# A change to a kernel

A Trainium2 kernel in raw Bass. Each change is traced through the code before it is run; then its result is given, and at the end why.

## The inputs

The reference program's inputs, by name, type and shape:

~~~text
x: float32 [16, 128, 128]
ctx_1024: float32 [16, 77, 128]
g_xattn: float32 [1]
g_ffn: float32 [1]
L0_xattn_Wq: float32 [128, 128]
L0_xattn_Wk: float32 [128, 128]
L0_xattn_Wv: float32 [128, 128]
L0_xattn_gru_wih: float32 [384, 128]
L0_xattn_gru_whh: float32 [384, 128]
L0_xattn_gru_bih: float32 [384]
L0_xattn_gru_bhh: float32 [384]
L0_xattn_slot_norm_w: float32 [128]
L0_xattn_input_norm_w: float32 [128]
L0_ffn_Wg: float32 [128, 8]
L0_ffn_W_in: float32 [8, 128, 512]
L0_ffn_W_out: float32 [8, 256, 128]
~~~

## The kernel

This version passes the check below. Parts that the changes do not touch are left out, as marked.

~~~python
from contextlib import ExitStack
import concourse.bass as bass
from concourse import mybir
F32 = mybir.dt.float32
F32R = mybir.dt.float32r
BF16 = mybir.dt.bfloat16
I32 = mybir.dt.int32
ALU = mybir.AluOpType
ACT = mybir.ActivationFunctionType
AX = mybir.AxisListType
P = 128
D = 128
K = 128
NUM_ITERS = 3
LN_EPS = 1e-5
RMS_EPS = 1e-6
ATTN_EPS = 1e-6
SCALE = D ** -0.5
GB = 4
GN = GB * K
TOPK = 2
def flamingo_block(nc, x, ctx_in, g_xattn, g_ffn, Wq, Wk, Wv, wih, whh, bih, bhh, slot_w, input_w, Wg, W_in, W_out,
                   out):
    B, _, _ = x.shape
    M = ctx_in.shape[1]
    E = Wg.shape[1]
    F = W_out.shape[1]
    G = B // GB
    NS = G * NUM_ITERS
    CAP = -(-TOPK * B * K * 5 // (4 * E))
    CH = CAP // P
    WIN = 2 * CAP
    PAY = 8
    ROW = D + PAY
    TOK1, PR, RK, EX1 = D, D + 1, D + 3, D + 5
    T = B * K
    FC = F // P
    NA = 3
    HALF = [(0, NA), (NA, CH)]
    NCT = [6, 5, 5]
    CT0 = [0, 6, 11]
    FAR = 1.0e5
    assert CAP % P == 0 and K == P and D == P and sum(NCT) == B
    with ExitStack() as st:
        def sb(name, shape, dt=F32):
            return st.enter_context(nc.sbuf_tensor(name, shape, dt))
        def sem(name):
            return st.enter_context(nc.semaphore(name))
        shares = nc.dram_tensor("shares", [TOPK * T, D], F32, kind="Internal").ap()
        windows = nc.dram_tensor("windows", [E * WIN, ROW], F32, kind="Internal").ap()
# ... lines 51 to 129 left out
        before = sb("before", [P, G + 1, TOPK * E], BF16)
# ... lines 131 to 162 left out
        bank = [st.enter_context(nc.psum_tensor(f"bank{i}", [P, 512], F32)) for i in range(8)]
        score_ps, turn_ps = bank[0], bank[1]
        hr_ps, hz_ps, hn_ps, xn_ps = bank[4:8]
        def rank_ps(g):
            return bank[3 if g else 0][:, 0:GB * TOPK * E]
        def upd_ps(j):
            return bank[2 + j // 2][:, (j % 2) * 256:(j % 2) * 256 + D + 1]
        names = ("ld_rows ld_wqk ld_wv ld_whh ld_wih ld_wg ld_g consts ident_ok pre_mm pre_act pre_dve cols_ok "
                 "csq_ok csum_ok cms_ok rstdc_ok st0_ok mv0_ok ve0_ok rs0_ok sq0_ok sqe_ok rstd_ready slots0_ok "
                 "hcols_ok biases_ok tg_ok vones_ok "
                 "upd_done upd_out updT_done updT_out state_turned stats_sum sms_ready scores_done scores_out "
                 "scoresT_done nmaxraw_ok nmax_ready exp_done zinv_ok probs_ready asum_ok ainv_ok hn_done hn_out "
                 "r_gate z_gate n_gate r_done z_done rhn_ok narg_ready cand_ready diff_ok gdiff_ok state_ready "
                 "x1_ready st1_ok mv1_ok ve1_ok rs1_ok rows_ready lg_done logit_ok centre_ok wgc_ok std0_ok xw_ok nmr_ok ft earg_ok ex_ok "
# ... lines 177 to 179 left out
        S = {n: sem(n) for n in names}
# ... lines 181 to 189 left out
        FIRST = 7
        def taken(i):
            return S["pre_" + jobs[i][3]], sum(j[3] == jobs[i][3] for j in jobs[:i + 1])
        def job(what, part):
            return [j[:2] for j in jobs].index((what, part))
        UNITS = 2 * FC
        LINKS = 9
        def later(e, first=2):
            return not isinstance(e, int) or e >= first
        def load_shares(eng, g):
            for k, dst in enumerate((slots0, x_tok)):
                r0 = k * T + g * GN
                eng.dma_start(dst[:, g * GB:(g + 1) * GB, :], shares[r0:r0 + GN, :].rearrange("(b p) d -> p b d", p=P))\
                    .then_inc(ld_share[g], 16)
        def store_out(eng, g):
            eng.wait_ge(S["out_ready"], g + 1)
            eng.dma_start(out[g * GB:(g + 1) * GB].rearrange("b p d -> p b d"),
                          x1[:, g * GB:(g + 1) * GB, :]).then_inc(S["stored"], 16)
        @block.sync
        def _(sp):
            def load_ctx(c):
                c0, n = CT0[c], NCT[c]
                sp.dma_start(ctx_tok[:, c0:c0 + n, :], ctx_in[c0:c0 + n].rearrange("b m d -> m b d"))\
                    .then_inc(ld_ctx[c], 16)
# ... lines 214 to 239 left out
            def read_window(e, h):
                first = sp.value_load(start[0:1, e:e + 1] if isinstance(e, int) else start[0:1, bass.ds(e, 1)],
                                      min_val=0, max_val=E * WIN - CAP)
                if later(e):
                    sp.wait_ge(S["winT_done"], e - 1)
                    sp.wait_ge(S["gate_ok"], e - 1)
                sp.dma_start(win[:, h].rearrange("p c r -> p (c r)"),
                             windows[bass.ds(first, CAP), :].rearrange("(p c) r -> p (c r)", c=CH))\
                    .then_inc(S[f"win_read{h}"], 16)
            def load_weights(e0, h, units0):
                e = e0 + h
                sp.wait_ge(S["unit_done"], units0 + (h - 1) * UNITS)
                sp.dma_start(win_w[:, h, :], W_in[bass.ds(e, 1)].rearrange("a d f -> d (a f)"))\
                    .then_inc(S[f"ld_win{h}"], 16)
                sp.wait_ge(S["outB_done"], e - 1)
                sp.dma_start(wout_w[:, h], W_out[bass.ds(e, 1)].rearrange("a (c p) h -> p (a c) h", p=P))\
                    .then_inc(S[f"ld_wout{h}"], 16)
# ... lines 257 to 272 left out
        def _(pool):
# ... lines 274 to 292 left out
            def power(dst, src, n, done):
                pool.tensor_tensor(dst, src, neg_half[0:dst.shape[0], 0:n], ALU.pow).then_inc(done, 1)
            def rstd_x(g):
                pool.wait_ge(S["ve0_ok"], g + 1)
                power(rs0[:, g * GB:(g + 1) * GB], ve0[:, g * GB:(g + 1) * GB], GB, S["rs0_ok"])
            def rstd_slots(g):
                pool.wait_ge(S["sqe_ok"], g + 1)
                power(rstd[:, g * GB:(g + 1) * GB], sq0[:, g * GB:(g + 1) * GB], GB, S["rstd_ready"])
            def rstd_ctx(g):
                c = slice(g * GB, (g + 1) * GB)
                pool.wait_ge(S["csum_ok"], g + 1)
                pool.tensor_scalar(cms[:, c], csum[:, c], 1.0 / D, RMS_EPS, ALU.mult, ALU.add)\
                    .then_inc(S["cms_ok"], 1)
                pool.wait_ge(S["cms_ok"], g + 1)
                power(rstd_c[:, c], cms[:, c], GB, S["rstdc_ok"])
            def split_state(g, before):
                state, hi, lo = (t[:, g * GB:(g + 1) * GB, :].rearrange("p b k -> p (b k)")
                                 for t in (slotsT, state_hi, state_lo))
                pool.tensor_tensor(hi, state, zeros[:, 0:GN], ALU.add).then_inc(S["hi_ok"], 1)
                pool.wait_ge(S["hi_ok"], before + 1)
                pool.tensor_tensor(lo, state, hi, ALU.subtract).then_inc(S["split_ok"], 1)
            def split_first(g):
                pool.wait_ge(*taken(job("slots0T", g)))
                split_state(g, g)
# ... lines 317 to 331 left out
            def step(s, g):
                c = slice((g - 2) % G * GB, (g - 2) % G * GB + GB)
                pool.wait_ge(S["sms_ready"], s - 1)
                power(rstd[:, c], sms[:], GB, S["rstd_ready"])
                pool.wait_ge(S["state_ready"], s - 1)
                split_state((g - 2) % G, s + (G - 2))
            with pool.Fori(2, NS - 2, G) as s0:
                for k in range(G):
                    step(s0 + k, (k + 2) % G)
# ... lines 341 to 343 left out
            def place(g):
                pool.wait_ge(S["dest_ok"], g + 1)
                if g == 0:
                    pool.wait_ge(S["zeroed"], 16 * E)
                for b in range(g * GB, (g + 1) * GB):
                    for k in range(TOPK):
                        pool.indirect_dma_start(windows, bass.IndirectOffsetOnAxis(dest[:, b, k:k + 1], 0),
                                                rows_sb[:, b, :], None, bounds_check=E * WIN - 1,
                                                oob_is_err=False).then_inc(S["scattered"], 16)
# ... lines 353 to 363 left out
        def _(act):
            def load_x(g):
                act.dma_start(x_tok[:, g * GB:(g + 1) * GB, :],
                              x[g * GB:(g + 1) * GB].rearrange("b p d -> p b d")).then_inc(ld_x[g], 16)
            load_x(0)
            for i, v in enumerate((bih, bhh)):
                act.dma_start(prow[3 * i:3 * i + 3, :], v.rearrange("(c p) -> c p", p=D)).then_inc(S["ld_rows"], 16)
            for g in range(1, G):
                load_x(g)
            act.wait_ge(S["consts"], 1)
            nc.scalar.activation(tg[:, 0:1], neg_half[:, 0:1], ACT.Exp).then_inc(S["tg_ok"], 1)
            def context_squares(g):
                for b in range(g * GB, (g + 1) * GB):
                    act.wait_ge(ld_ctx[0 if b < CT0[1] else 1 if b < CT0[2] else 2], 16)
                    last = nc.scalar.activation(csq[:, b, :], ctx_tok[:, b, :], ACT.Square,
                                                accum_out=csum[:, b:b + 1])
                last.then_inc(S["csum_ok"], 1)
            def take(i):
                what, part, bk, who = jobs[i]
                act.wait_ge(S["pre_mm"], i + 1)
                if what == "ctxT":
                    b0, n = CT0[part], NCT[part]
                    src, dst = bank[bk][:, 0:n * M], ctxT[:, b0:b0 + n, :].rearrange("p b m -> p (b m)")
                elif what == "slots0T":
                    src = bank[bk][:]
                    dst = slotsT[:, part * GB:(part + 1) * GB, :].rearrange("p b k -> p (b k)")
                else:
                    src, hi = bank[bk][:, 0:3 * D], {"whhT": whh_hi, "wihT": wih_hi}[what]
                    nc.scalar.activation(hi[:].rearrange("p c d -> p (c d)"), src, ACT.Copy)\
                        .then_inc(S["w_hi_ok"], 1)
                    return
                nc.scalar.activation(dst, src, ACT.Copy).then_inc(S["pre_act"], 1)
            context_squares(0)
            for i in (0, 2, 4, 5):
                take(i)
            context_squares(1)
            for i in (8, 9):
                take(i)
            def exps(s, g):
                par = g % 2
                act.wait_ge(S["nmax_ready"], s + 1)
                if not isinstance(s, int) or s >= 2:
                    act.wait_ge(S["upd_done"], s - 1)
                for j in range(GB):
                    b = g * GB + j
                    last = nc.scalar.activation(probs[:, par, j, :], turn_ps[0:M, j * K:(j + 1) * K], ACT.Exp,
                                                bias=nmax[:, j:j + 1], scale=rstd_c[:, b:b + 1],
                                                accum_out=zsum[:, j:j + 1])
                last.then_inc(S["exp_done"], 1)
            def stats(s):
                act.wait_ge(S["state_turned"], s - 1)
                act.wait_ge(S["sms_ready"], s - 2)
                for j in range(GB):
                    last = nc.scalar.activation(sjunk[:, j, :], turn_ps[:, j * D:(j + 1) * D], ACT.Square,
                                                accum_out=ssum[:, j:j + 1])
                last.then_inc(S["stats_sum"], 1)
            def candidate(s):
                act.wait_ge(S["narg_ready"], s + 1)
                if not isinstance(s, int) or s >= 1:
                    act.wait_ge(S["state_ready"], s)
                nc.scalar.activation(cand[:], narg[:], ACT.Tanh, bias=cols[:, 2:3]).then_inc(S["cand_ready"], 1)
            def step(s, g, with_stats=True, with_next=True, then=None):
                if with_stats:
                    stats(s)
                act.wait_ge(S["updT_done"], s + 1)
                if not isinstance(s, int) or s >= 1:
                    act.wait_ge(S["n_gate"], s)
                nc.scalar.activation(upd_hi[:], bank[2][:], ACT.Copy).then_inc(S["updT_out"], 1)
                if not isinstance(s, int) or s >= 1:
                    candidate(s - 1)
                if then is not None:
                    route_exp(then)
                act.wait_ge(S["hn_done"], s + 1)
                if not isinstance(s, int) or s >= 1:
                    act.wait_ge(S["rhn_ok"], s)
                nc.scalar.activation(hnb[:], hn_ps[:], ACT.Identity, bias=hcols[:, 5:6], scale=0.5)\
                    .then_inc(S["hn_out"], 1)
                if with_next:
                    exps(s + 1, (g + 1) % G)
                act.wait_ge(S["r_gate"], s + 1)
                nc.scalar.activation(tr[:], hr_ps[:], ACT.Tanh, bias=rzb[:, 0:1], scale=0.5).then_inc(S["r_done"], 1)
                act.wait_ge(S["z_gate"], s + 1)
                if not isinstance(s, int) or s >= 1:
                    act.wait_ge(S["gdiff_ok"], s)
                nc.scalar.activation(tz[:], hz_ps[:], ACT.Tanh, bias=rzb[:, 1:2], scale=0.5).then_inc(S["z_done"], 1)
            def rows(g):
                act.wait_ge(S["nmr_ok"], g + 1)
                for b in range(g * GB, (g + 1) * GB):
                    last = nc.scalar.activation(rows_sb[:, b, 0:D], x1[:, b, :], ACT.Identity,
                                                bias=nmr[:, b:b + 1], scale=rs1[:, b:b + 1])
                last.then_inc(S["rows_ready"], 1)
            def route_exp(g):
                act.wait_ge(S["earg_ok"], g + 1)
                act.wait_ge(S["rs1_ok"], g + 1)
                for j in range(GB):
                    last = nc.scalar.activation(ex[:, j, :], earg[:, j, :], ACT.Exp,
                                                scale=rs1[:, g * GB + j:g * GB + j + 1], accum_out=pz[:, j:j + 1])
                last.then_inc(S["ex_ok"], 1)
            exps(0, 0)
            take(10)
            context_squares(2)
            context_squares(3)
            take(13)
            take(17)
            act.wait_ge(S["biases_ok"], 1)
            act.wait_ge(S["ld_g"], 32)
            act.wait_ge(S["tg_ok"], 1)
            nc.scalar.activation(tg[:], gts[:], ACT.Tanh).then_inc(S["tg_ok"], 1)
            for s in range(2):
                step(s, s, with_stats=False)
            with act.Fori(2, NS - 2, G) as s0:
                for k in range(G):
                    step(s0 + k, (k + 2) % G)
            step(NS - 2, 2, with_stats=False)
            rows(0)
            step(NS - 1, 3, with_stats=False, with_next=False, then=0)
            candidate(NS - 1)
            rows(1)
            route_exp(1)
            for g in range(2, G):
                rows(g)
                route_exp(g)
            def turn_out(e, h):
                act.wait_ge(S["winT_done"], e + 1)
                if later(e):
                    act.wait_ge(S["unit_done"], (e - 1) * UNITS)
                nc.scalar.activation(winT[:, h, 0:4 * P], bank[4][:], ACT.Copy)
                nc.scalar.activation(winT[:, h, 4 * P:CAP], bank[5][:, 0:CAP - 4 * P], ACT.Copy)\
                    .then_inc(S["winT_out"], 1)
            def expert(e0, h, units0, last=False):
                for u in range(UNITS):
                    half = u // FC
                    n = (HALF[half][1] - HALF[half][0]) * P
                    q = units0 + (h * UNITS + u)
                    act.wait_ge(S["unit_done"], q + 1)
                    if later(q):
                        act.wait_ge(S["hid_done"], q - 1)
                    nc.scalar.activation(act_a[:, u % 2, 0:n], bank[2 * (u % 2)][:, 0:n], ACT.Gelu)\
                        .then_inc(S["gelu_done"], 1)
                    if u == FC - 1 and not last:
                        turn_out(e0 + (h + 1), 1 - h)
            turn_out(0, 0)
            for h in range(2):
                expert(0, h, 0)
            with act.Fori(2, E - 2, 2) as e0:
                units0 = act.snap(e0 * UNITS)
                for h in range(2):
                    expert(e0, h, units0)
            for h in range(2):
                expert(E - 2, h, (E - 2) * UNITS, last=h == 1)
            for k in range(2):
                act.wait_ge(S[f"shared{k}"], 16 * CH * E // 2)
            for g in range(1, G, 2):
                load_shares(act, g)
            for g in range(1, G, 2):
                store_out(act, g)
        @block.tensor
        def _(pe):
            def prepare(i):
                what, part, bk, who = jobs[i]
                for k in range(i):
                    if jobs[k][2] == bk:
                        pe.wait_ge(*taken(k))
                if what == "params":
                    pe.wait_ge(S["ld_rows"], 64)
                    nc.tensor.transpose(bank[bk][:, 0:8], prow[:], ident[0:8, 0:8])
                    pe.wait_ge(S["ld_wqk"], 32)
                    nc.tensor.matmul(bank[bk][:, 256:384], wk_sb[:], wq_sb[:], start=True, stop=True)
                    pe.wait_ge(S["ld_wv"], 16)
                    last = nc.tensor.transpose(bank[bk][:, 128:256], wv_sb[:], ident[:])
                elif what == "ctxT":
                    pe.wait_ge(S["ident_ok"], 2)
                    pe.wait_ge(ld_ctx[part], 16)
                    for n in range(NCT[part]):
                        last = nc.tensor.transpose(bank[bk][:, n * M:(n + 1) * M], ctx_tok[:, CT0[part] + n, :],
                                                   ident[0:M, 0:M])
# ... lines 540 to 568 left out
            def score(s, g):
                if not isinstance(s, int) or s >= 1:
                    pe.wait_ge(S["scores_out"], s)
                if not isinstance(s, int) or s >= G:
                    pe.wait_ge(S["state_ready"], s - G + 1)
                for j in range(GB):
                    b = g * GB + j
                    last = nc.tensor.matmul(score_ps[:, j * (M + E):(j + 1) * (M + E)], slotsT[:, b, :], score_w[:, b, :],
                                            start=True, stop=True)
                last.then_inc(S["scores_done"], 1)
            def turn_scores(s, stats_before):
                pe.wait_ge(S["scores_out"], s + 1)
                if stats_before is not None:
                    pe.wait_ge(*stats_before)
                for j in range(GB):
                    last = nc.tensor.transpose(turn_ps[0:M, j * K:(j + 1) * K], scores[:, j, :], ident[:])
                last.then_inc(S["scoresT_done"], 1)
            def turn_state(s, g):
                pe.wait_ge(S["state_ready"], s + 1)
                for j in range(GB):
                    last = nc.tensor.transpose(turn_ps[:, j * D:(j + 1) * D], slotsT[:, g * GB + j, :], ident[:])
                last.then_inc(S["state_turned"], 1)
            def update(s, g):
                pe.wait_ge(S["probs_ready"], s + 1)
                if not isinstance(s, int) or s >= 1:
                    pe.wait_ge(S["upd_lo_ok"], s)
                for j in range(GB):
                    last = nc.tensor.matmul(upd_ps(j), probs[:, g % 2, j, :], v_one[:, g * GB + j, :],
                                            start=True, stop=True)
                last.then_inc(S["upd_done"], 1)
            def turn_update(s):
                pe.wait_ge(S["upd_out"], s + 1)
                for j in range(GB):
                    last = nc.tensor.transpose(bank[2][:, j * K:(j + 1) * K], upd[:, j, :], ident[:])
                last.then_inc(S["updT_done"], 1)
            def product(out, w_hi, w_lo, x_hi, x_lo, start, stop):
                nc.tensor.matmul(out, w_hi, x_hi, start=start, stop=False)
                nc.tensor.matmul(out, w_hi, x_lo, start=False, stop=False)
                return nc.tensor.matmul(out, w_lo, x_hi, start=False, stop=stop)
            def of_state(out, c, g, stop):
                hi, lo = (t[:, g * GB:(g + 1) * GB, :].rearrange("p b k -> p (b k)") for t in (state_hi, state_lo))
                return product(out[:], whh_hi[:, c, :], whh_lo[:, c, :], hi, lo, True, stop)
            def of_update(out, c, start):
                return product(out[:], wih_hi[:, c, :], wih_lo[:, c, :], upd_hi[:], upd_lo[:], start, True)
            def gate_hn(s, g):
                pe.wait_ge(S["split_ok"], s + 1)
                if not isinstance(s, int) or s >= 1:
                    pe.wait_ge(S["hn_out"], s)
                of_state(hn_ps, 2, g, True).then_inc(S["hn_done"], 1)
            def gates_h(s, g):
                if not isinstance(s, int) or s >= 1:
                    pe.wait_ge(S["r_done"], s)
                of_state(hr_ps, 0, g, False)
                if not isinstance(s, int) or s >= 1:
                    pe.wait_ge(S["z_done"], s)
                of_state(hz_ps, 1, g, False)
            def gates_x(s):
                pe.wait_ge(S["upd_lo_ok"], s + 1)
                of_update(hr_ps, 0, False).then_inc(S["r_gate"], 1)
                of_update(hz_ps, 1, False).then_inc(S["z_gate"], 1)
                if not isinstance(s, int) or s >= 1:
                    pe.wait_ge(S["narg_ready"], s)
                of_update(xn_ps, 2, True).then_inc(S["n_gate"], 1)
            def logits(g):
                pe.wait_ge(S["state_ready"], NS - G + g + 1)
                pe.wait_ge(S["scores_out"], NS)
                if g:
                    pe.wait_ge(S["logit_ok"], g)
                    pe.wait_ge(S["rank_out"], 1)
                for j in range(GB):
                    last = nc.tensor.matmul(bank[0][:, 384 + j * E:384 + (j + 1) * E], slotsT[:, g * GB + j, :],
                                            score_w[:, 0, M:M + E], start=True, stop=True)
                last.then_inc(S["lg_done"], 1)
            def ranks(g):
                W = TOPK * E
                o = rank_ps(g)
                now = oh[:, g % 2].rearrange("p t k e -> p (t k e)")
                pe.wait_ge(S["before_ok"], g + 1)
                if g:
                    pe.wait_ge(S["rank_out"], g)
                pe.wait_ge(S["oh_ok"], g + 1)
                nc.tensor.matmul(o, ones_b[:], before[:, g, :].unsqueeze(1).to_broadcast([P, GB, W]),
                                 start=True, stop=False)
                for j in range(1, GB):
                    for k in range(j, GB):
                        nc.tensor.matmul(o[:, k * W:(k + 1) * W], ones_b[:], now[:, (j - 1) * W:j * W],
                                         start=False, stop=False, skip_group_check=True)
                nc.tensor.matmul(o, tri[:], now, start=False, stop=True).then_inc(S["rank_done"], 1)
            for i in range(FIRST):
                prepare(i)
            pe.wait_ge(*taken(job("slots0T", 0)))
            pe.wait_ge(*taken(job("router", 0)))
            score(0, 0)
            for i in range(FIRST, FIRST + 3):
                prepare(i)
            turn_scores(0, None)
            for i in range(FIRST + 3, len(jobs)):
                prepare(i)
            pe.wait_ge(*taken(len(jobs) - 1))
            pe.wait_ge(*taken(job("v", 3)))
            def step(s, g, stats_before):
                update(s, g)
                if not isinstance(s, int) or s >= 2:
                    turn_state(s - 2, (g - 2) % G)
                score(s + 1, (g + 1) % G)
                turn_update(s)
                gate_hn(s, g)
                turn_scores(s + 1, stats_before)
                gates_h(s, g)
                gates_x(s)
            for s in range(2):
                step(s, s, None)
            with pe.Fori(2, NS - 2, G) as s0:
                for k in range(G):
                    step(s0 + k, (k + 2) % G, (S["stats_sum"], s0 + (k - 1)))
            step(NS - 2, 2, (S["x1_ready"], 1))
            s, g = NS - 1, 3
            logits(0)
            update(s, g)
            turn_state(s - 2, 1)
            gate_hn(s, g)
            ranks(0)
            turn_update(s)
            gates_h(s, g)
            gates_x(s)
            logits(1)
            ranks(1)
            pe.wait_ge(S["x1_ready"], 2)
            turn_state(NS - 2, 2)
            logits(2)
            ranks(2)
            pe.wait_ge(S["x1_ready"], 3)
            turn_state(NS - 1, 3)
            logits(3)
            ranks(3)
            pe.wait_ge(S["before_ok"], G + 1)
            nc.tensor.matmul(bank[7][:, 0:E], ones_b[:], before[:, G, 0:E], start=True, stop=True)\
                .then_inc(S["cnt_done"], 1)
            def turn_window(e, h, dmas):
                pe.wait_ge(S[f"win_read{h}"], dmas)
                if later(e, 1):
                    pe.wait_ge(S["winT_out"], e)
                for c in range(CH):
                    o = bank[4][:, c * P:(c + 1) * P] if c < 4 else bank[5][:, 0:P]
                    last = nc.tensor.transpose(o, win[:, h, c, 0:D], ident[:])
                last.then_inc(S["winT_done"], 1)
            def unit(e, h, units0, dma0, half, f):
                u = half * FC + f
                q = units0 + (h * UNITS + u)
                c0, c1 = HALF[half][0] * P, HALF[half][1] * P
                if later(q):
                    pe.wait_ge(S["hid_done"], q - 1)
                if u == 0:
                    pe.wait_ge(S[f"ld_win{h}"], dma0 + 16)
                    pe.wait_ge(S["winT_out"], e + 1)
                for k in range(2):
                    last = nc.tensor.matmul(bank[2 * (u % 2) + k][:, 0:c1 - c0],
                                            win_w[:, h, k * F + f * P:k * F + (f + 1) * P],
                                            winT[:, h, c0:c1], start=True, stop=True)
                last.then_inc(S["unit_done"], 1)
            def down(e, h, units0, dma0, half):
                if half == 0:
                    pe.wait_ge(S[f"ld_wout{h}"], dma0 + 16)
                pe.wait_ge(S["hid_done"], units0 + (h * UNITS + (half + 1) * FC))
                for c in range(*HALF[half]):
                    for f in range(FC):
                        last = nc.tensor.matmul(bank[6 + half][:, (c - HALF[half][0]) * D:(c - HALF[half][0] + 1) * D],
                                                hid[:, h, f, c * P:(c + 1) * P], wout_w[:, h, f, :],
                                                start=(f == 0), stop=(f == FC - 1))
                last.then_inc(S["outB_done" if half else "outA_done"], 1)
            def expert(e0, h, units0, dma0, last=False):
                e = e0 + h
                for f in range(FC):
                    unit(e, h, units0, dma0, 0, f)
                if not last:
                    turn_window(e0 + (h + 1), 1 - h, dma0 + (16 + 16 * h))
                for f in range(FC):
                    unit(e, h, units0, dma0, 1, f)
                for half in range(2):
                    down(e, h, units0, dma0, half)
            turn_window(0, 0, 16)
            for h in range(2):
                expert(0, h, 0, 0)
# ... lines 752 to 759 left out
        def _(dve):
            def bc(ap, n):
                return ap.unsqueeze(ap.ndim).to_broadcast(list(ap.shape) + [n])
# ... lines 763 to 783 left out
            def apply_x(g):
                dve.wait_ge(S["rs0_ok"], g + 1)
                for b in range(g * GB, (g + 1) * GB):
                    last = nc.vector.tensor_scalar(slots0[:, b, :], x_tok[:, b, :], mv0[:, b, 0:1], rs0[:, b:b + 1],
                                                   ALU.subtract, ALU.mult)
                last.then_inc(S["slots0_ok"], 1)
                c = slice(g * GB, (g + 1) * GB)
                nc.vector.tensor_tensor(std0[:, c], ve0[:, c], rs0[:, c], ALU.mult).then_inc(S["std0_ok"], 1)
            def take(i):
# ... lines 793 to 815 left out
                else:
                    c = slice(part * GB, (part + 1) * GB)
                    dve.wait_ge(S["rstdc_ok"], part + 1)
                    nc.vector.tensor_tensor(v_one[:, c, 0:D], bank[bk][0:M, :].rearrange("p (b d) -> p b d", d=D),
                                            bc(rstd_c[:, c], D), ALU.mult).then_inc(S["pre_dve"], 1)
            def scale_scores(s, g, x_round=None):
                dve.wait_ge(S["scores_done"], s + 1)
                dve.wait_ge(S["rstd_ready"], s + 1)
                if not isinstance(s, int) or s >= 1:
                    dve.wait_ge(S["scoresT_done"], s)
                src = score_ps[:, 0:GB * (M + E)].rearrange("p (b m) -> p b m", m=M + E)
                if x_round is not None:
                    dve.wait_ge(S["std0_ok"], g + 1)
                    nc.vector.tensor_tensor(xw[:, x_round, g * GB:(g + 1) * GB, :], src[:, :, M:M + E],
                                            bc(std0[:, g * GB:(g + 1) * GB], E), ALU.mult).then_inc(S["xw_ok"], 1)
                nc.vector.tensor_tensor(scores[:], src[:, :, 0:M],
                                        bc(rstd[:, g * GB:(g + 1) * GB], M), ALU.mult).then_inc(S["scores_out"], 1)
            def neg_max(s, g):
                dve.wait_ge(S["scoresT_done"], s + 1)
                nc.vector.tensor_reduce(nmax_raw[:], turn_ps[0:M, :].rearrange("p (b k) -> p b k", k=K), AX.X,
                                        ALU.max, negate=True).then_inc(S["nmaxraw_ok"], 1)
                dve.wait_ge(S["nmaxraw_ok"], s + 1)
                if not isinstance(s, int) or s >= 1:
                    dve.wait_ge(S["exp_done"], s)
                nc.vector.tensor_tensor(nmax[:], nmax_raw[:], rstd_c[:, g * GB:(g + 1) * GB], ALU.mult)\
                    .then_inc(S["nmax_ready"], 1)
            def norm_probs(s, g):
                dve.wait_ge(S["exp_done"], s + 1)
                nc.vector.reciprocal(zinv[:], zsum[:]).then_inc(S["zinv_ok"], 1)
                dve.wait_ge(S["zinv_ok"], s + 1)
                nc.vector.tensor_tensor(probs[:, g % 2], probs[:, g % 2], bc(zinv[:], K), ALU.mult)\
                    .then_inc(S["probs_ready"], 1)
            def norm_update(s):
                dve.wait_ge(S["upd_done"], s + 1)
                for h in range(2):
                    src = bank[2 + h][:].rearrange("p (b w) -> p b w", w=256)[:, :, D]
                    last = nc.vector.tensor_scalar(asum[:, 2 * h:2 * h + 2], src, ATTN_EPS, None, ALU.add)
                last.then_inc(S["asum_ok"], 1)
                dve.wait_ge(S["asum_ok"], s + 1)
                nc.vector.reciprocal(ainv[:], asum[:]).then_inc(S["ainv_ok"], 1)
                dve.wait_ge(S["ainv_ok"], s + 1)
                if not isinstance(s, int) or s >= 1:
                    dve.wait_ge(S["updT_done"], s)
                for h in range(2):
                    src = bank[2 + h][:].rearrange("p (b w) -> p b w", w=256)[:, :, 0:D]
                    last = nc.vector.tensor_tensor(upd[:, 2 * h:2 * h + 2, :], src, bc(ainv[:, 2 * h:2 * h + 2], D),
                                                   ALU.mult)
                last.then_inc(S["upd_out"], 1)
            def reset_gate(s):
                dve.wait_ge(S["r_done"], s + 1)
                dve.wait_ge(S["hn_out"], s + 1)
                nc.vector.scalar_tensor_tensor(rhn[:], tr[:], 1.0, hnb[:], ALU.add, ALU.mult)\
                    .then_inc(S["rhn_ok"], 1)
            def cand_arg(s):
                dve.wait_ge(S["n_gate"], s + 1)
                dve.wait_ge(S["rhn_ok"], s + 1)
                if not isinstance(s, int) or s >= 1:
                    dve.wait_ge(S["cand_ready"], s)
                nc.vector.tensor_tensor(narg[:], rhn[:], xn_ps[:], ALU.add).then_inc(S["narg_ready"], 1)
            def new_state(s, g):
                state = slotsT[:, g * GB:(g + 1) * GB, :].rearrange("p b k -> p (b k)")
                dve.wait_ge(S["cand_ready"], s + 1)
                nc.vector.tensor_tensor(diff[:], state, cand[:], ALU.subtract).then_inc(S["diff_ok"], 1)
                dve.wait_ge(S["diff_ok"], s + 1)
                dve.wait_ge(S["z_done"], s + 1)
                nc.vector.scalar_tensor_tensor(gdiff[:], tz[:], 1.0, diff[:], ALU.add, ALU.mult)\
                    .then_inc(S["gdiff_ok"], 1)
                dve.wait_ge(S["gdiff_ok"], s + 1)
                nc.vector.scalar_tensor_tensor(state, gdiff[:], 0.5, cand[:], ALU.mult, ALU.add)\
                    .then_inc(S["state_ready"], 1)
            def low_update(s):
                dve.wait_ge(S["updT_out"], s + 1)
                nc.vector.tensor_tensor(upd_lo[:], bank[2][:], upd_hi[:], ALU.subtract).then_inc(S["upd_lo_ok"], 1)
            def mean_squares(s):
                dve.wait_ge(S["stats_sum"], s - 1)
                nc.vector.tensor_scalar(sms[:], ssum[:], 1.0 / D, RMS_EPS, ALU.mult, ALU.add)\
                    .then_inc(S["sms_ready"], 1)
            def step(s, g, x_round=None):
                if not isinstance(s, int) or s >= 1:
                    cand_arg(s - 1)
                norm_update(s)
                scale_scores(s + 1, (g + 1) % G, x_round)
                neg_max(s + 1, (g + 1) % G)
                low_update(s)
                if not isinstance(s, int) or s >= 1:
                    new_state(s - 1, (g - 1) % G)
                if not isinstance(s, int) or s >= 2:
                    mean_squares(s)
                norm_probs(s + 1, (g + 1) % G)
                reset_gate(s)
            n_ft = [0]
            def link(ins):
                n_ft[0] += 1
                ins.then_inc(S["ft"], 1)
                dve.wait_ge(S["ft"], n_ft[0])
            def residual(g):
                c = slice(g * GB, (g + 1) * GB)
                dve.wait_ge(S["state_turned"], NS - G + g + 1)
                dve.wait_ge(S["tg_ok"], 2)
                nc.vector.scalar_tensor_tensor(x1[:, c, :].rearrange("p b d -> p (b d)"), turn_ps[:], tg[:, 0:1],
                                               x_tok[:, c, :].rearrange("p b d -> p (b d)"), ALU.mult, ALU.add)\
                    .then_inc(S["x1_ready"], 1)
            def moments(g):
                c = slice(g * GB, (g + 1) * GB)
                dve.wait_ge(S["x1_ready"], g + 1)
                for b in range(g * GB, (g + 1) * GB):
                    last = nc.vector.bn_stats(st6[:, b, :], x1[:, b, :])
                link(last)
                for b in range(g * GB, (g + 1) * GB):
                    last = nc.vector.bn_aggr(mv1[:, b, :], st6[:, b, :])
                link(last)
                nc.vector.tensor_scalar(ve1[:, g, :], mv1[:, c, 1], LN_EPS, None, ALU.add).then_inc(S["ve1_ok"], 1)
            def rstd_newton(g):
                dve.wait_ge(S["ve1_ok"], g + 1)
                v = ve1[:, g, :]
                link(nc.vector.tensor_scalar(nw_i[:], v.bitcast(I32), 1, None, ALU.logical_shift_right))
                link(nc.vector.tensor_scalar(nw_y[:].bitcast(I32), nw_i[:], -1.0, float(0x5F3759DF), ALU.mult, ALU.add))
                for i in range(3):
                    link(nc.vector.tensor_tensor(nw_t[:], nw_y[:], nw_y[:], ALU.mult))
                    link(nc.vector.scalar_tensor_tensor(nw_t[:], nw_t[:], -0.5, v, ALU.mult, ALU.mult))
                    dst = rs1[:, g * GB:(g + 1) * GB] if i == 2 else nw_y[:]
                    last = nc.vector.scalar_tensor_tensor(dst, nw_t[:], 1.5, nw_y[:], ALU.add, ALU.mult)
                    if i < 2:
                        link(last)
                last.then_inc(S["rs1_ok"], 1)
            def shift(g):
                c = slice(g * GB, (g + 1) * GB)
                dve.wait_ge(S["rs1_ok"], g + 1)
                nc.vector.scalar_tensor_tensor(nmr[:, c], mv1[:, c, 0], -1.0, rs1[:, c], ALU.mult, ALU.mult)\
                    .then_inc(S["nmr_ok"], 1)
            def choose(g):
                q = g % 2
                dve.wait_ge(S["lg_done"], g + 1)
                dve.wait_ge(S["consts"], 8)
                dve.wait_ge(S["xw_ok"], g + 1)
                nc.vector.scalar_tensor_tensor(logit[:], bank[0][:, 384:384 + GB * E]
                                               .rearrange("p (t e) -> p t e", e=E), tg[:, 0:1],
                                               xw[:, 0, g * GB:(g + 1) * GB, :], ALU.mult, ALU.add)\
                    .then_inc(S["logit_ok"], 1)
                dve.wait_ge(S["logit_ok"], g + 1)
                for j in range(GB):
                    last = nc.vector.max(srt[:, j, :], logit[:, j, :])
                link(last)
                for j in range(GB):
                    last = nc.vector.max_index(who[:, j, :], srt[:, j, :], logit[:, j, :])
                link(last)
                nc.vector.tensor_tensor(oh[:, q], eid[:].unsqueeze(1).unsqueeze(1).to_broadcast([P, GB, TOPK, E]),
                                        bc(who[:, :, 0:TOPK], E), ALU.is_equal).then_inc(S["oh_ok"], 1)
                nc.vector.tensor_tensor(earg[:], srt[:], srt[:, :, 0:1].to_broadcast([P, GB, E]), ALU.subtract)\
                    .then_inc(S["earg_ok"], 1)
                nc.vector.tensor_scalar(brow[:], who[:, :, 0:TOPK], float(WIN), CAP - 1.0, ALU.mult, ALU.add)
                dve.wait_ge(S["oh_ok"], g + 1)
                link(nc.vector.tensor_reduce(osum[:], oh[:, q].rearrange("p t k e -> p (k e) t"), AX.X, ALU.add))
                nc.vector.tensor_tensor(before[:, g + 1, :], before[:, g, :], osum[:], ALU.add)\
                    .then_inc(S["before_ok"], 1)
                nc.vector.tensor_copy(rows_sb[:, g * GB:(g + 1) * GB, EX1], who[:, :, 1])
            def route(g):
                c = slice(g * GB, (g + 1) * GB)
                rk = rows_sb[:, c, RK:RK + TOPK]
                dve.wait_ge(S["rank_done"], g + 1)
                nc.vector.tensor_tensor(prod[:], oh[:, g % 2], rank_ps(g)
                                        .rearrange("p (t k e) -> p t k e", k=TOPK, e=E), ALU.mult)\
                    .then_inc(S["rank_out"], 1)
                dve.wait_ge(S["rank_out"], g + 1)
                link(nc.vector.tensor_reduce(rk, prod[:], AX.X, ALU.add))
                nc.vector.tensor_scalar(far[:], rk, float(CAP), FAR, ALU.is_ge, ALU.mult)
                nc.vector.tensor_tensor(dest_f[:, :, 0], brow[:, :, 0], rk[:, :, 0], ALU.subtract)
                link(nc.vector.scalar_tensor_tensor(dest_f[:, :, 1], rk[:, :, 1], 1.0, brow[:, :, 1], ALU.add,
                                                    ALU.add))
                nc.vector.tensor_tensor(dest[:, c, :], dest_f[:], far[:], ALU.add)
                dve.wait_ge(S["ex_ok"], g + 1)
                link(nc.vector.reciprocal(pinv[:], pz[:]))
                nc.vector.tensor_tensor(rows_sb[:, c, PR:PR + TOPK], ex[:, :, 0:TOPK], bc(pinv[:], TOPK), ALU.mult)\
                    .then_inc(S["dest_ok"], 1)
            norm_x(0)
            norm_x(1)
            apply_x(0)
            take(1)
            take(3)
            take(6)
            apply_x(1)
            scale_scores(0, 0, x_round=0)
            norm_x(2)
            dve.wait_ge(S["rstdc_ok"], 1)
            neg_max(0, 0)
            dve.wait_ge(S["vones_ok"], 2)
            take(7)
            norm_x(3)
            apply_x(2)
            norm_probs(0, 0)
            for i in (9, 10, 11, 12):
                take(i)
            nc.vector.tensor_scalar(hcols[:], cols[:, 0:6], 0.5, None, ALU.mult).then_inc(S["hcols_ok"], 1)
            apply_x(3)
            for i in (14, 15, 16):
                take(i)
            dve.wait_ge(S["hcols_ok"], 1)
            nc.vector.tensor_tensor(rzb[:], hcols[:, 0:2], hcols[:, 3:5], ALU.add).then_inc(S["biases_ok"], 1)
            for s in range(2):
                step(s, s, x_round=0)
            with dve.Fori(2, NS - 2, G) as s0:
                later_round = dve.snap((s0 - 2) // G)
                for k in range(G):
                    step(s0 + k, (k + 2) % G, x_round=later_round if k == 0 else None)
            s, g = NS - 2, 2
            cand_arg(s - 1)
            norm_update(s)
            scale_scores(s + 1, 3)
            residual(0)
            neg_max(s + 1, 3)
            low_update(s)
            new_state(s - 1, 1)
            norm_probs(s + 1, 3)
            moments(0)
            reset_gate(s)
            s, g = NS - 1, 3
            cand_arg(s - 1)
            choose(0)
            shift(0)
            norm_update(s)
            residual(1)
            low_update(s)
            moments(1)
            route(0)
            new_state(s - 1, 2)
            choose(1)
            shift(1)
            reset_gate(s)
            cand_arg(s)
            residual(2)
            route(1)
            new_state(s, 3)
            moments(2)
            rstd_newton(2)
            shift(2)
            choose(2)
            residual(3)
            route(2)
            moments(3)
            rstd_newton(3)
            shift(3)
            choose(3)
            route(3)
            dve.wait_ge(S["cnt_done"], 1)
            link(nc.vector.tensor_copy(cnt[:], bank[7][:, 0:E]))
            link(nc.vector.tensor_scalar(start_f[:], cnt[:], float(CAP), None, ALU.min))
            nc.vector.tensor_tensor(start[:], first_row[:], start_f[:], ALU.subtract)\
                .then_inc(S["start_ok"], 1)
            def places(e, h, dma0, shared_before, links0):
                w = win[:, h]
                before = links0 + h * LINKS
                dve.wait_ge(S[f"win_read{h}"], dma0 + 16)
                nc.vector.tensor_tensor(m_eq[:], eid[:].unsqueeze(1).to_broadcast([P, CH, E]),
                                        bc(w[:, :, EX1], E), ALU.is_equal).then_inc(S["gate_step"], 1)
                nc.vector.tensor_scalar(m_b[:], w[:, :, EX1], e_now[:], None, ALU.not_equal)
                dve.wait_ge(S["gate_step"], before + 1)
                nc.vector.tensor_tensor(m_eq[:], m_eq[:], cnt[:].unsqueeze(1).to_broadcast([P, CH, E]),
                                        ALU.mult).then_inc(S["gate_step"], 1)
                nc.vector.tensor_scalar(m_z[:], w[:, :, TOK1], 0.0, FAR, ALU.is_equal, ALU.mult)
                dve.wait_ge(S["gate_step"], before + 2)
                nc.vector.tensor_reduce(m_n[:], m_eq[:], AX.X, ALU.add).then_inc(S["gate_step"], 1)
                nc.vector.tensor_scalar(m_t[:], w[:, :, TOK1], T - 1.0, None, ALU.add)
                nc.vector.scalar_tensor_tensor(m_p[:, :, 0], w[:, :, RK], float(CAP), w[:, :, PR], ALU.is_lt,
                                               ALU.mult)
                dve.wait_ge(S["gate_step"], before + 3)
                nc.vector.tensor_tensor(m_n[:], m_n[:], w[:, :, RK + 1], ALU.add).then_inc(S["gate_step"], 1)
                nc.vector.tensor_scalar(e_now[:], e_now[:], 1.0, None, ALU.add)
                dve.wait_ge(S["gate_step"], before + 4)
                nc.vector.scalar_tensor_tensor(m_p[:, :, 1], m_n[:], float(CAP), w[:, :, PR + 1], ALU.is_lt,
                                               ALU.mult).then_inc(S["gate_step"], 1)
                nc.vector.scalar_tensor_tensor(m_t[:], m_b[:], -float(T), m_t[:], ALU.mult, ALU.add)
                dve.wait_ge(S["gate_step"], before + 5)
                nc.vector.tensor_tensor(m_a[:], m_p[:, :, 0], m_p[:, :, 1], ALU.add)
                nc.vector.tensor_tensor(m_d[:], m_p[:, :, 0], m_p[:, :, 1], ALU.subtract)\
                    .then_inc(S["gate_step"], 1)
                if shared_before is not None:
                    dve.wait_ge(S[f"shared{h}"], shared_before)
                dve.wait_ge(S["gate_step"], before + 6)
                nc.vector.tensor_tensor(idx[:, h, :], m_t[:], m_z[:], ALU.add).then_inc(S["idx_ok"], 1)
                nc.vector.tensor_scalar(m_a[:], m_a[:], 1e-9, None, ALU.max).then_inc(S["gate_step"], 1)
            def gates(h, links0):
                before = links0 + h * LINKS
                dve.wait_ge(S["gate_step"], before + 7)
                nc.vector.reciprocal(m_i[:], m_a[:])
                nc.vector.tensor_tensor(m_d[:], m_d[:], m_b[:], ALU.mult).then_inc(S["gate_step"], 1)
                dve.wait_ge(S["gate_step"], before + 8)
                nc.vector.tensor_tensor(m_d[:], m_d[:], m_p[:, :, 1], ALU.add).then_inc(S["gate_step"], 1)
                dve.wait_ge(S["gate_step"], before + 9)
                nc.vector.scalar_tensor_tensor(m_g[:, h, :], m_d[:], tg[:, 1:2], m_i[:], ALU.mult, ALU.mult)\
                    .then_inc(S["gate_ok"], 1)
# ... lines 1106 to 1142 left out
_INS = ["x", "ctx_1024", "g_xattn", "g_ffn", "L0_xattn_Wq", "L0_xattn_Wk", "L0_xattn_Wv", "L0_xattn_gru_wih",
        "L0_xattn_gru_whh", "L0_xattn_gru_bih", "L0_xattn_gru_bhh", "L0_xattn_slot_norm_w",
        "L0_xattn_input_norm_w", "L0_ffn_Wg", "L0_ffn_W_in", "L0_ffn_W_out"]
def kernel(**inputs):
# ... lines 1147 to 1152 left out
    for name in _INS:
        a = _np.ascontiguousarray(inputs[name])
        arrays[f"in_{name}_dram"] = a
        args.append(nc.dram_tensor(f"in_{name}_dram", a.shape, _mybir.dt.from_np(a.dtype), kind="ExternalInput").ap())
    shape = inputs["x"].shape
    args.append(nc.dram_tensor("out_0_dram", shape, _mybir.dt.float32, kind="ExternalOutput").ap())
# ... lines 1159 to 1162 left out
~~~

## The check

Each version is built for the chip and then run in the instruction-level simulator with its race detector on. The run must end, and the outputs must be finite and agree with the reference within bounds. A version can fail by a data race, a semaphore race, a deadlock, NaN or inf, wrong values, a read of memory that it has not written, or a refusal by the build. The simulator fills memory that was never written with NaN and refuses most reads of bytes that still belong to an earlier tile.

## Change 1, to the kernel above

~~~diff
--- before.py
+++ after.py
@@ -425,21 +425,22 @@
             def step(s, g, with_stats=True, with_next=True, then=None):
                 if with_stats:
                     stats(s)
+                if not isinstance(s, int) or s >= 1:
+                    candidate(s - 1)
                 act.wait_ge(S["updT_done"], s + 1)
                 if not isinstance(s, int) or s >= 1:
                     act.wait_ge(S["n_gate"], s)
                 nc.scalar.activation(upd_hi[:], bank[2][:], ACT.Copy).then_inc(S["updT_out"], 1)
-                if not isinstance(s, int) or s >= 1:
-                    candidate(s - 1)
                 if then is not None:
+                    rows(then)
                     route_exp(then)
+                if with_next:
+                    exps(s + 1, (g + 1) % G)
                 act.wait_ge(S["hn_done"], s + 1)
                 if not isinstance(s, int) or s >= 1:
                     act.wait_ge(S["rhn_ok"], s)
                 nc.scalar.activation(hnb[:], hn_ps[:], ACT.Identity, bias=hcols[:, 5:6], scale=0.5)\
                     .then_inc(S["hn_out"], 1)
-                if with_next:
-                    exps(s + 1, (g + 1) % G)
                 act.wait_ge(S["r_gate"], s + 1)
                 nc.scalar.activation(tr[:], hr_ps[:], ACT.Tanh, bias=rzb[:, 0:1], scale=0.5).then_inc(S["r_done"], 1)
                 act.wait_ge(S["z_gate"], s + 1)
@@ -475,7 +476,6 @@
                 for k in range(G):
                     step(s0 + k, (k + 2) % G)
             step(NS - 2, 2, with_stats=False)
-            rows(0)
             step(NS - 1, 3, with_stats=False, with_next=False, then=0)
             candidate(NS - 1)
             rows(1)
@@ -667,13 +667,14 @@
             pe.wait_ge(*taken(len(jobs) - 1))
             pe.wait_ge(*taken(job("v", 3)))
             def step(s, g, stats_before):
-                update(s, g)
                 if not isinstance(s, int) or s >= 2:
+                    pe.wait_ge(S["exp_done"], s + 1)
                     turn_state(s - 2, (g - 2) % G)
                 score(s + 1, (g + 1) % G)
+                update(s, g)
+                turn_scores(s + 1, stats_before)
+                gate_hn(s, g)
                 turn_update(s)
-                gate_hn(s, g)
-                turn_scores(s + 1, stats_before)
                 gates_h(s, g)
                 gates_x(s)
             for s in range(2):
@@ -682,12 +683,13 @@
                 for k in range(G):
                     step(s0 + k, (k + 2) % G, (S["stats_sum"], s0 + (k - 1)))
             step(NS - 2, 2, (S["x1_ready"], 1))
+            logits(0)
+            ranks(0)
             s, g = NS - 1, 3
-            logits(0)
+            pe.wait_ge(S["exp_done"], NS)
+            turn_state(s - 2, 1)
             update(s, g)
-            turn_state(s - 2, 1)
             gate_hn(s, g)
-            ranks(0)
             turn_update(s)
             gates_h(s, g)
             gates_x(s)
@@ -891,10 +893,10 @@
                 nc.vector.tensor_scalar(sms[:], ssum[:], 1.0 / D, RMS_EPS, ALU.mult, ALU.add)\
                     .then_inc(S["sms_ready"], 1)
             def step(s, g, x_round=None):
+                scale_scores(s + 1, (g + 1) % G, x_round)
                 if not isinstance(s, int) or s >= 1:
                     cand_arg(s - 1)
                 norm_update(s)
-                scale_scores(s + 1, (g + 1) % G, x_round)
                 neg_max(s + 1, (g + 1) % G)
                 low_update(s)
                 if not isinstance(s, int) or s >= 1:
@@ -1018,22 +1020,22 @@
                 for k in range(G):
                     step(s0 + k, (k + 2) % G, x_round=later_round if k == 0 else None)
             s, g = NS - 2, 2
+            scale_scores(s + 1, 3)
             cand_arg(s - 1)
+            residual(0)
             norm_update(s)
-            scale_scores(s + 1, 3)
-            residual(0)
             neg_max(s + 1, 3)
             low_update(s)
             new_state(s - 1, 1)
             norm_probs(s + 1, 3)
+            reset_gate(s)
+            choose(0)
             moments(0)
-            reset_gate(s)
             s, g = NS - 1, 3
             cand_arg(s - 1)
-            choose(0)
+            residual(1)
             shift(0)
             norm_update(s)
-            residual(1)
             low_update(s)
             moments(1)
             route(0)
~~~

### Trace

1. Hunks in the diff's order.
- ACT `step`: `candidate(s-1)` moves ahead of the `upd_hi` copy; `rows(then)` joins `route_exp(then)`; `exps(s+1)` moves ahead of `hnb` (turn_ps = bank 1, probs, zsum, hn_ps = bank 6).
- ACT tail: the separate `rows(0)` goes.
- PE `step`: new wait `exp_done >= s+1`, then `turn_state(s-2)`, `score(s+1)`, `update(s)`, `turn_scores(s+1)`, `gate_hn`, `turn_update` (banks 0 to 3 and 6).
- PE tail: `logits(0)` and `ranks(0)` (bank 0) come before `turn_state(9)` and `update(11)`.
- DVE `step`: `scale_scores(s+1)` goes first.
- DVE tail: `residual(0)`, `choose(0)`, `moments(0)` and `residual(1)` move.
Partly left out: pool tail, jobs and declarations. G=4 and NS=12, because `sum(NCT)==B` gives B=16.

2. Can the new PE wait close a cycle? Trip s=2 needs exp_done 3, from `exps(2)` in ACT step 1. That needs nmax_ready 3, from `neg_max(2)` in DVE step 1, which needs `turn_scores(2)` in PE step 1. All lie one step back. `turn_state(0)` needs state_ready 1, from `new_state(0)` in DVE step 1. No cycle here.

3. Middle trip s=5. PE: exp_done 6, state_ready 4, then `score(6)` with scores_out 6 and state_ready 3. DVE `scale_scores(6)` needs scores_done 7, scoresT_done 6 and rstd_ready 7. Four initial rstd counts plus pool steps 2..4 make 7; pool step 4 needs sms_ready 3, from `mean_squares(4)`. Then `cand_arg(4)` has n_gate 5 and rhn_ok 5 from step 4. `update(5)` has probs_ready 6, `norm_update(5)` follows, and `turn_scores(6)` needs scores_out 7 and stats_sum 4. ACT `stats(5)` supplies 4 after state_turned 4.

4. Does ACT then block? `candidate(4)` needs narg_ready 5, given before `norm_update(5)`. The `upd_hi` copy needs updT_done 6; `turn_update(5)` comes after `gate_hn(5)`, whose hn_out 5 is from ACT step 4. `exps(6)` needs nmax_ready 7, which `neg_max(6)` gives with no need of hnb. `low_update(5)`, `gates_x(5)`, `tr`, `new_state(4)` giving gdiff_ok 5, `tz` and `reset_gate(5)` then follow. This trip closes.

5. Is bank 1 overwritten under a reader? Before `turn_state(s-2)` the last reader is `exps(s)`, closed by exp_done s+1; `neg_max(s)` precedes it through nmax_ready. Before `turn_scores(s+1)` the reader is `stats(s)`, closed by `stats_before` = s-1. For s=0,1, `update(s)` still precedes `turn_scores` and its probs_ready s+1 implies the exps are done.

6. Is zsum or probs overwritten by the earlier `exps(s+1)`? nmax_ready s+2 comes after `norm_probs(s)` on DVE, and the parity buffer is freed by upd_done s. hnb and tr are held by rhn_ok s. upd_hi is held by n_gate s, and that follows upd_lo_ok s, so the `low_update(s-1)` read is covered. cand is held by `state_ready >= s`, inside `candidate`.

7. Is `score(1)`, now ahead of `update(0)`, short of an order? Bank 0 is held by scores_out 1. Its slotsT operand was turned by jobs preceding `taken(len(jobs)-1)`. The job table is left out, but both printed `taken` waits stand before the steps. `update` into banks 2 and 3 still waits upd_lo_ok s, after norm_update, the copy and `low_update`.

8. Tail s=10. `turn_state(8)` raises state_turned to 9. DVE runs `scale_scores(11)`, `cand_arg(9)`, `residual(0)` with 9 met, and x1_ready 1 frees `turn_scores(11)`. `logits(0)` needs state_ready 9 and scores_out 12; both come early. `ranks(0)` needs oh_ok 1 from `choose(0)`, behind `norm_probs(11)` and `reset_gate(10)`; these need exp_done 12, r_done 11 and hn_out 11, all served by step 10 work that PE issued before `logits(0)`. oh_ok also follows logit_ok, so bank 0 has no PE write against the DVE logit read.

9. Last trip. PE takes exp_done 12 and state_ready 10, then state_turned 10. DVE `cand_arg(10)` releases ACT `candidate(10)`; `residual(1)` reads bank 1, and the next writer `turn_state(10)` waits x1_ready 2. `shift(0)` needs rs1_ok 1 from the left-out pool tail, and `moments(0)` is already issued. ACT copies upd_hi, then `rows(0)` needs nmr_ok 1 and `route_exp(0)` needs earg_ok 1. DVE `route(0)` needs rank_done 1 and ex_ok 1. Neither waits on `new_state(10)`, which follows. `logits(1)` waits rank_out 1. This closes.

10. Same-engine reads on VectorE: does any move put a reader right behind its writer? The Trainium skill's VectorE page warns that DRAIN does not make that safe. `cand_arg` keeps `rhn_ok`, `shift(0)` reads mv1 behind `link(last)`, and `route(0)` reads oh and brow behind later links. `n_ft` counts in emission order, so the moved links still match.

11. No new operand, shape or allocation appears. The riskiest access is the early `turn_state` write to bank 1, closed by `pe.wait_ge(S["exp_done"], s + 1)`. The left-out pool tail is the residual doubt. The forecast is a pass.

Verdict before the run: it passes the check (chance of passing: 88 in 100).

### Result

The version passed the check.

## Why change 1 passed

A near version deadlocked:

~~~text
DeadlockException: Deadlock detected!
simulate(): machine quiescent with 40 timeline(s) still parked — deadlock:
  core 0 I-1543: parked on SemWait { wait: SyncWait { sync_type: semaphore, id: 209, ant_name: Some("upd_lo_ok"), wait_mode: sem_ge_imm, wait_value: Some(12), wait_reg: None }, receive_overhead_ns: 29 }
  core 0 I-2363: parked on SemWait { wait: SyncWait { sync_type: semaphore, id: 132, ant_name: Some("updT_out"), wait_mode: sem_ge_imm, wait_value: Some(12), wait_reg: None }, receive_overhead_ns: 7 }
[cut]
~~~

From that version to this one:

~~~diff
--- before.py
+++ after.py
@@ -433,4 +433,5 @@
                 nc.scalar.activation(upd_hi[:], bank[2][:], ACT.Copy).then_inc(S["updT_out"], 1)
                 if then is not None:
+                    rows(then)
                     route_exp(then)
                 if with_next:
@@ -476,5 +477,4 @@
                     step(s0 + k, (k + 2) % G)
             step(NS - 2, 2, with_stats=False)
-            rows(0)
             step(NS - 1, 3, with_stats=False, with_next=False, then=0)
             candidate(NS - 1)
@@ -1035,7 +1035,7 @@
             cand_arg(s - 1)
             residual(1)
+            shift(0)
             norm_update(s)
             low_update(s)
-            shift(0)
             moments(1)
             route(0)
~~~

The easiest place to break is the last trip, s = 11, between ACT and DVE. `low_update(11)` waits `updT_out >= 12`, and ACT gives that increment only with the `upd_hi` copy of `step(NS - 1, ...)`. `rows(0)` waits `nmr_ok >= 1`, which `shift(0)` gives.

The near version had `rows(0)` ahead of that ACT step and `shift(0)` behind `low_update(s)`. ACT stood at `rows(0)`, so the copy never issued. DVE stood at `updT_out` 12, so `shift(0)` never issued. PE then stood in `gates_x(11)` at `upd_lo_ok` 12. The message prints exactly those two waits. The ACT wait on `nmr_ok` is in the cut part, so it is likely, from the code.

This version has `rows(then)` after the copy, and `shift(0)` ahead of `norm_update(s)` and `low_update(s)`. Each move alone opens the cycle by the code (each alone: not run). The original kernel also kept `rows(0)` before the step, but its `shift(0)` preceded `norm_update(s)` and `low_update(s)`.

The rule comes from the code and is confirmed by the message: each engine takes its waits in program order, so a wait must not stand ahead of the increment that its own producer is waiting for.

On a chip. No chip run of this version is shown, and a pass in the simulator leaves that open.

The trace in hindsight. Step 9 decided it: it follows `rows(0)` after the `upd_hi` copy to `nmr_ok` 1, and `shift(0)` to `rs1_ok` 1. It does not set `shift(0)` against `low_update(11)` and `updT_out` 12, the pair that hung the near version, and step 11 names the bank 1 write as the riskiest place instead. The recounts hold: `rstd_ready` 7, `stats_sum` 4, `state_turned` 9 and then 10, `exp_done` 12. Steps 7 and 9 lean on left-out lines, the job table and the Pool tail that raises `rs1_ok`; the pass settles that neither blocks this run.

To carry over. When a tail's in-order work is shuffled on two engines, list for each moved wait what its producer's engine must pass first, and check that none of those waits needs an increment issued after the moved wait, as with `rows(0)`/`nmr_ok` against `low_update`/`updT_out`.
